# A change to a kernel

A Trainium2 kernel in raw Bass. Each change is traced through the code before it is run; then its result is given, and at the end why.

## The inputs

From the reference program:

~~~python
kernel_name = 'mk_decoder_preln_d1_seqx_r8_5bb291'
~~~

The reference program's inputs, by name, type and shape:

~~~text
x: float32 [8, 256, 128]
ctx_1024: float32 [8, 256, 128]
L0_attn_norm_w: float32 [128]
L0_attn_Wq: float32 [128, 1024]
L0_attn_Wkv: float32 [128, 2048]
L0_attn_Wout: float32 [1024, 128]
L0_attn_Wg: float32 [128, 16]
L0_ffn_Wg: float32 [128, 12]
L0_ffn_Wup: float32 [12, 128, 512]
L0_ffn_bup: float32 [12, 512]
L0_ffn_Wdown: float32 [12, 512, 128]
L0_ffn_bdown: float32 [12, 128]
~~~

## The kernel

This version passes the check below. Parts that the changes do not touch are left out, as marked.

~~~python
from contextlib import ExitStack
import numpy as np
import concourse.bass as bass
from concourse import mybir
F32 = mybir.dt.float32
F32R = mybir.dt.float32r
BF16 = mybir.dt.bfloat16
I32 = mybir.dt.int32
ALU = mybir.AluOpType
ACT = mybir.ActivationFunctionType
AX = mybir.AxisListType
P = 128
B, S, D = 8, 256, 128
T = S // P
NT = B * T
H, DH = 16, 64
PAIRS = H // 2
BLOCKS = 3
RH, RD = 16, 8
HALF = RH * RD * RD // 2
E, HID, TOPK = 12, 512, 3
HC = HID // P
N = B * S
SLOTS = 256
HALVES = SLOTS // P
UNITS = (N * TOPK + E * (P - 1)) // P
EARLY = -(-((B - 2) * S * TOPK - E * (SLOTS - 1)) // SLOTS)
SMALL = E - 1
NEXT = -(-((B - 1) * S * TOPK - E * (SLOTS - 1)) // SLOTS)
LATE = -(-(UNITS - HALVES * NEXT - SMALL) // HALVES)
BIG = NEXT + LATE
PLAIN = NEXT
# ... lines 33 to 39 stand in the diff
FOUT = 4
SCALE = DH ** -0.5
NEG = -3.0e38
FOUND = 3.0e38
LN_EPS = 1e-5
RMS_EPS = float(np.finfo(np.float32).eps)
# ... lines 46 to 50 left out
def retention_tables():
    half = RD // 2
    base = (np.arange(0, RD, 2, dtype=np.float32) + np.float32(0.4 * RD)) / np.float32(1.4 * RD)
    pos = np.arange(S, dtype=np.float32)
    scale = base[None, :] ** (pos / np.float32(512.0))[:, None]
# ... lines 56 to 58 left out
    decay = gamma.astype(np.float64)[None, :] ** np.arange(S)[:, None]
    sign = np.tile([-1.0, 1.0], half)
    out = []
    for s, g in ((scale, decay), (1.0 / scale, 1.0 / decay)):
        for f, w in ((np.cos(angle), np.ones(RD)), (np.sin(angle), sign)):
            t = np.repeat(f.astype(np.float64) * s, 2, axis=1) * w
            out.append((g[:, :, None] * t[:, None, :]).reshape(S, RH * RD))
    return np.stack(out).reshape(4, T, P, D).transpose(2, 0, 1, 3).astype(np.float32).copy()
def bc(ap, dim, n):
    shape = list(ap.shape)
    return ap.unsqueeze(dim).broadcast_to(shape[:dim] + [n] + shape[dim:])
def decoder(nc, x, ctx, norm_w, wq, wkv, wout, wg, f_wg, f_wup, f_bup, f_wdown, f_bdown, tables, out):
    with ExitStack() as stack:
        def sb(name, shape, dt=F32):
            return stack.enter_context(nc.sbuf_tensor(name, shape, dt))
        def bank(name):
            return stack.enter_context(nc.psum_tensor(name, [P, 512], F32))
        def sem(name):
            return stack.enter_context(nc.semaphore(name))
        x_all = sb("x_all", [P, NT, D])
        wq_sb = sb("wq_sb", [P, H * DH])
        wkv_sb = sb("wkv_sb", [P, 2 * H * DH])
        wout_sb = sb("wout_sb", [P, PAIRS, D])
# ... lines 82 to 84 left out
        tab = sb("tab", [P, 4, T, D])
        bup_sb = sb("bup_sb", [P, E, HC])
        bup_rows = sb("bup_rows", [E * HC, P])
        xT_hi = sb("xT_hi", [P, S], F32R)
        xT_lo = sb("xT_lo", [P, S], F32R)
        xN = sb("xN", [P, S])
        xN_hi = sb("xN_hi", [P, S], F32R)
        xN_lo = sb("xN_lo", [P, S], F32R)
        qk = sb("qk", [P, 2, S])
        ident = sb("ident", [P, P])
        pick16 = sb("pick16", [P, 2, P], BF16)
        mask16 = sb("mask16", [P, 2, 2, DH], BF16)
# ... lines 97 to 110 left out
        xrn = sb("xrn", [P, T, D])
        gexp = sb("gexp", [P, T, H])
        gate1 = sb("gate1", [P, T, H])
        gate = sb("gate", [P, T, H])
        v_sb = sb("v_sb", [P, T, H, DH])
        nmx = sb("nmx", [P, 2, 2, 2])
        p_sb = sb("p_sb", [P, 2, 2, BLOCKS * P])
# ... lines 118 to 124 stand in the diff
        bst = sb("bst", [P, T, 6])
        bmv = sb("bmv", [P, T, 2])
        brs = sb("brs", [P, T])
        brs3 = sb("brs3", [P, T])
        xn2 = sb("xn2", [P, T, D])
        xc3 = sb("xc3", [P, T, D])
        xn3 = sb("xn3", [P, T, D])
        xn3T = sb("xn3T", [P, S])
        ctx_b = sb("ctx_b", [P, T, D])
        kq1 = sb("kq1", [P, T, D])
        kq2 = sb("kq2", [P, T, D])
        kt = sb("kt", [P, T, D])
        qt = sb("qt", [P, T, D])
# ... lines 138 to 141 left out
        ret = sb("ret", [P, T, D])
# ... lines 143 to 157 left out
        filled = sb("filled", [P, E])
        place = sb("place", [P, T, E])
        slot1 = sb("slot1", [P, T, E])
        last3 = sb("last3", [P, T, MAX8])
        same = sb("same", [P, T, TOPK, E])
        samew = sb("samew", [P, T, TOPK, E])
# ... lines 164 to 170 stand in the diff
        more = sb("more", [P, E, N // SLOTS])
        more128 = sb("more128", [P, E, N // P])
        units = sb("units", [P, E])
        tiles_of = sb("tiles_of", [P, E])
        upto = sb("upto", [P, E, E])
        uptot = sb("uptot", [P, E, E])
# ... lines 177 to 180 left out
        landed = sb("landed", [P, DEPTH], I32)
# ... lines 182 to 189 left out
        base = sb("base", [P, E + 1])
        jump = sb("jump", [P, E])
        first_plan = sb("first_plan", [P, 2, EARLY], I32)
        next_plan = sb("next_plan", [P, 2, NEXT - EARLY], I32)
        plan = sb("plan", [P, 2, LATE], I32)
        small_plan = sb("small_plan", [P, 2, E], I32)
        pad_row = sb("pad_row", [P, E], I32)
        wup_all = sb("wup_all", [P, E, HID])
        wdn_all = sb("wdn_all", [P, E, HC, D])
        row_i = sb("row_i", [P, DEPTH, HALVES], I32)
        weight = sb("weight", [P, DEPTH, HALVES])
        bdn_sb = sb("bdn_sb", [P, E, D])
        with ExitStack() as first:
# ... lines 203 to 205 left out
            wv_hi, wv_lo = early("wv_hi", [P, H * DH]), early("wv_lo", [P, H * DH])
            wqk_hi, wqk_lo = early("wqk_hi", [P, 2, H * DH]), early("wqk_lo", [P, 2, H * DH])
        hT = sb("hT", [P, 2, HC, SLOTS])
        y_in = sb("y_in", [P, TOPK * FOUT * D])
        y_sb = sb("y_sb", [P, DEPTH, HALVES, D])
        wup_hi = sb("wup_hi", [P, 2, HID], F32R)
        wup_lo = sb("wup_lo", [P, 2, HID], F32R)
        xgT_hi = sb("xgT_hi", [P, 2, SLOTS], F32R)
        xgT_lo = sb("xgT_lo", [P, 2, SLOTS], F32R)
        xg = sb("xg", [P, DEPTH, HALVES, ROW])
        xgT_full = sb("xgT_full", [P, 2, SLOTS])
        y3 = [a[:, 0:TOPK * FOUT * D].rearrange("p (k n d) -> p k n d", k=TOPK, n=FOUT) for a in (
            wkv_sb, y_in,
            p_sb[:, :, :, :].rearrange("p a h k -> p (a h k)"), pT[:, :, :, :].rearrange("p a h k -> p (a h k)"))]
# ... lines 220 to 224 left out
        tb = [bank("tb_a"), bank("tb_b")]
        ob = bank("ob")
        xb = bank("xb")
        ffn_up = [[sc[:, 0, :], sc[:, 2, :]], tb]
        ffn_T = sc[:, 1, :]
        def halves(n):
            return HALVES if n < BIG else 1
# ... lines 232 to 240 left out
            if n < NEXT:
                return next_plan, n - EARLY
            return (plan, n - NEXT) if n < BIG else (small_plan, n - BIG)
        def state_bank(b, half):
            return ob if b == B - 1 and half else xb
        def ffn_out(n):
# ... lines 247 to 258 stand in the diff
        consts = sem("consts")
        consts_v = sem("consts_v")
        tables_ready = sem("tables_ready")
        pe_bup, a_bup, a_wqk = sem("pe_bup"), sem("a_bup"), sem("a_wqk")
        stat1 = sem("stat1")
        pe_S, pe_T, pe_PV, pe_Z, pe_XT, pe_G, pe_V, pe_OUT, pe_RET, pe_XN, pe_LG = (
            sem(n) for n in ("pe_S", "pe_T", "pe_PV", "pe_Z", "pe_XT", "pe_G", "pe_V", "pe_OUT",
                             "pe_RET", "pe_XN", "pe_LG"))
        v_nm, v_split, v_xlo, v_rg, v_norm, v_V, v_x1, v_x2, v_xn2, v_ret, v_xc3, v_xn3, v_lg, v_dl, v_xrn, v_chain = (
            sem(n) for n in ("v_nm", "v_split", "v_xlo", "v_rg", "v_norm", "v_V", "v_x1", "v_x2", "v_xn2", "v_ret", "v_xc3", "v_xn3",
                             "v_lg", "v_dl", "v_xrn", "v_chain"))
        a_P, a_PA, a_qk, a_hi_wv, a_PT, a_V, a_xT, a_xN, a_ge, a_xn3T, a_el = (
            sem(n) for n in ("a_P", "a_PA", "a_qk", "a_hi_wv", "a_PT", "a_V", "a_xT", "a_xN", "a_ge", "a_xn3T", "a_el"))
        a_kv, v_kv = sem("a_kv"), sem("v_kv")
        v_mean2, a_log1, a_guess1 = sem("v_mean2"), sem("a_log1"), sem("a_guess1")
        v_var, a_log, a_guess = sem("v_var"), sem("a_log"), sem("a_guess")
        p_kv, p_q, p_sum, p_ret, p_pack, p_keep, p_chain = (
            sem(n) for n in ("p_kv", "p_q", "p_sum", "p_ret", "p_pack", "p_keep", "p_chain"))
        pe_CNT, v_hit, v_filled, v_slot, v_pad, v_first, v_next, v_plan, v_fin = (sem(n) for n in ("pe_CNT", "v_hit", "v_filled", "v_slot", "v_pad", "v_first", "v_next", "v_plan", "v_fin"))
        f_row = sem("f_row")
# ... lines 279 to 284 stand in the diff
                return b[0] * per + (b[1] * per + k)
            return b * per + k
        def wait(eng, s, value):
            if not isinstance(value, int) or value > 0:
                eng.wait_ge(s, value)
        def back(b):
            return (b[0], b[1] - 1) if isinstance(b, tuple) else b - 1
        def after(b):
            return (b[0], b[1] + 1) if isinstance(b, tuple) else b + 1
        def tile_of(b, t):
            return (b[0] * T + (b[1] * T + t)) if isinstance(b, tuple) else b * T + t
# ... lines 296 to 302 left out
        def _(sp):
            x_v = x.rearrange("b (t p) d -> p (b t) d", p=P)
            sp.dma_start(x_all[:, 0:T, :], x_v[:, 0:T, :]).then_inc(ld_x, 16)
            sp.dma_start(wkv_sb[:, 0:H * DH], wkv[:, 0:H * DH]).then_inc(ld_wk, 16)
            sp.dma_start(wkv_sb[:, H * DH:], wkv[:, H * DH:]).then_inc(ld_wv, 16)
            sp.dma_start(x_all[:, T:NT, :], x_v[:, T:NT, :]).then_inc(ld_xs, 16)
            sp.dma_start(tab[:, :, :, :], tables).then_inc(ld_tab, 16)
            sp.dma_start(ctx_b[:, :, :], ctx[0].rearrange("(t p) d -> p t d", p=P)).then_inc(ld_ctx, 16)
# ... lines 311 to 324 stand in the diff
                if n >= DEPTH:
                    sp.wait_ge(f_row, n - DEPTH + 1)
                if n >= DEPTH and plain(n - DEPTH):
                    sp.wait_ge(f_T, n - DEPTH + 1)
                r = sp.value_load(table[0:1, 0, k:k + 1], min_val=0, max_val=E * CAP)
                if n == 0:
                    sp.wait_ge(pe_Z, B * PAIRS)
                    sp.wait_ge(dispatched, (1 + (B - 2) * T * TOPK) * 16)
                if n == EARLY:
# ... lines 334 to 350 stand in the diff
                    sp.wait_ge(v_plan, 2)
                load(n)
            sp.wait_ge(v_plan, 3)
            reached = [sp.value_load(landed[0:1, u:u + 1], min_val=results_before(BIG + (u - BIG) % DEPTH),
                                     max_val=results_before(TILES + (u - TILES) % DEPTH)) for u in range(DEPTH)]
            for u in range(DEPTH):
                sp.wait_ge(scattered[u], reached[u])
            y_v = ys.rearrange("(k n p) d -> p k n d", k=TOPK, p=P)
            for c in range(NT // FOUT):
                for k in range(TOPK):
                    n = slice(c * FOUT, (c + 1) * FOUT)
                    sp.dma_start(y3[c][:, k, :, :], y_v[:, k, n, :]).then_inc(ld_y[c], 16)
            out_v = out.rearrange("b (t p) d -> p (b t) d", p=P)
            for c in range(NT // FOUT):
                n = slice(c * FOUT, (c + 1) * FOUT)
                sp.wait_ge(f_out, c + 1)
                sp.dma_start(out_v[:, n, :], x_all[:, n, :]).then_inc(stored, 16)
            sp.wait_ge(stored, 16 * (NT // FOUT))
            for u in range(DEPTH):
                sp.wait_ge(scattered[u], results_before(TILES + (u - TILES) % DEPTH))
        @block.gpsimd
        def _(pool):
            pool.memset(ident[:, :], 0.0).then_inc(p_chain, 1)
            pool.wait_ge(p_chain, 1)
            pool.affine_select(out=ident[:, :], in_=ident[:, :], compare_op=ALU.not_equal, fill=1.0, base=0,
                               pattern=[[-1, P]], channel_multiplier=1).then_inc(consts, 1)
            pool.memset(pick16[0:DH, :, :], 0.0).then_inc(p_chain, 1)
            pool.memset(mask16[0:DH, :, :, :], 0.0).then_inc(p_chain, 1)
# ... lines 379 to 382 left out
            for n, start in ((0, 0), (1, DH - 1)):
                pool.affine_select(out=pick16[0:DH, n, :], in_=pick16[0:DH, n, :], compare_op=ALU.not_equal, fill=1.0, base=start,
                                   pattern=[[-1, P]], channel_multiplier=1).then_inc(p_chain, 1)
            pool.wait_ge(p_chain, 8)
            pool.affine_select(out=pick16[0:DH, 1, :], in_=pick16[0:DH, 1, :], compare_op=ALU.is_ge, fill=1.0, base=-DH,
                               pattern=[[1, P]], channel_multiplier=DH).then_inc(consts, 1)
            for n in range(2):
                pool.affine_select(out=mask16[0:DH, n, :, :], in_=mask16[0:DH, n, :, :], compare_op=ALU.is_ge, fill=NEG, base=-n,
                                   pattern=[[0, 2], [-1, DH]], channel_multiplier=1).then_inc(consts, 1)
            for m in (tri, tri16):
                pool.affine_select(out=m[:, :], in_=m[:, :], compare_op=ALU.is_ge, fill=0.0, base=0,
                                   pattern=[[1, P]], channel_multiplier=-1).then_inc(consts, 1)
            exact = dict(allow_small_or_imprecise_dtypes=True)
            pool.iota(region[:, :], [[CAP, E]], base=0, channel_multiplier=0, **exact).then_inc(tables_ready, 1)
            pool.iota(steps256[:, :], [[SLOTS, N // SLOTS]], base=0, channel_multiplier=0, **exact).then_inc(tables_ready, 1)
            pool.iota(steps128[:, :], [[P, N // P]], base=0, channel_multiplier=0, **exact).then_inc(tables_ready, 1)
            pool.iota(tau[:, :], [[1, LATE]], base=0, channel_multiplier=0, **exact).then_inc(tables_ready, 1)
# ... lines 400 to 410 stand in the diff
            LINKS = 3 + 1 + 3
            BASE = 8
            def rotate(b, link0, src, dst, which):
                c, s = tab[:, 2 * which], tab[:, 2 * which + 1]
                def pairs(a):
                    return a.rearrange("p t (n two) -> p t n two", two=2)
                pool.tensor_tensor(kq1[:, :, :], src[:, :, :], c, ALU.mult).then_inc(p_chain, 1)
                for a, o in ((0, 1), (1, 0)):
                    pool.tensor_tensor(pairs(kq2[:, :, :])[:, :, :, a], pairs(src[:, :, :])[:, :, :, o],
                                       pairs(s)[:, :, :, a], ALU.mult).then_inc(p_chain, 1)
                pool.wait_ge(p_chain, at(b, LINKS, BASE + link0 + 3))
                return pool.tensor_tensor(dst[:, :, :], kq1[:, :, :], kq2[:, :, :], ALU.add)
            def keys(b, at_b, link0):
                pool.wait_ge(ld_ctx, at(b, 16, 16))
                rotate(at_b, link0, ctx_b, kt, 1).then_inc(p_chain, 1)
            def outer(b):
                wait(pool, pe_RET, at(b, 4, 0))
                keys(b, b, 0)
                pool.wait_ge(p_chain, at(b, LINKS, BASE + 4))
                for t in range(T):
                    products(t, kv).then_inc(p_kv, 1)
            def first_outer():
                keys(0, 0, 0)
                pool.wait_ge(p_chain, BASE + 4)
                for t in range(T):
                    for half in range(2):
                        pool.wait_ge(v_nm, 2 * t + half + 3)
                        heads = slice(half * DH, (half + 1) * DH)
                        k = kt[:, t, heads].rearrange("p (h d) -> p h d", d=RD)
                        v = ctx_b[:, t, heads].rearrange("p (h e) -> p h e", e=RD)
                        ins = pool.tensor_tensor(kv[:, t, half, :].rearrange("p (h d e) -> p h d e", d=RD, e=RD),
                                                 bc(k, 3, RD), bc(v, 2, RD), ALU.mult)
                    ins.then_inc(p_kv, 1)
            def products(t, into):
                k = kt[:, t, :].rearrange("p (h d) -> p h d", h=RH)
                v = ctx_b[:, t, :].rearrange("p (h e) -> p h e", h=RH)
                o = into[:, t, :, :].rearrange("p a (h d e) -> p (a h) d e", d=RD, e=RD)
                return pool.tensor_tensor(o, bc(k, 3, RD), bc(v, 2, RD), ALU.mult)
# ... lines 449 to 464 left out
            def carry(n):
                return pool.tensor_tensor(spare_p[:, n:n + 1], tri[:, 0:1], tri[:, 0:1], ALU.mult)
            def pack(b):
                pool.wait_ge(v_xn3, at(b, 1, 1))
                wait(pool, dispatched, at(b, 16 * T * TOPK, 16))
                carry(0)
                for t in range(T):
                    ins = pool.tensor_copy(packed[:, t, :, 0:D], bc(xn3[:, t, :], 1, TOPK))
                ins.then_inc(p_pack, 1)
            def send(b, n):
                t, k = divmod(n, TOPK)
                pool.indirect_dma_start(
# ... lines 477 to 484 stand in the diff
            def keep(b):
                pool.wait_ge(v_x2, at(b, 1, 1))
                carry(2)
                pool.tensor_copy(x_all[:, bass.ds(tile_of(b, 0), T), :], x2b[:, :, :]).then_inc(p_keep, 1)
            def first_half(b, cur):
                begin(b)
                send(b, 0)
                pool.wait_ge(v_norm, at(cur, PAIRS, 1))
# ... lines 493 to 511 left out
            with pool.Fori(0, B - 3) as i:
# ... lines 513 to 520 left out
            products(0, kv_last).then_inc(p_kv, 1)
            keep(B - 2)
            products(1, kv_last).then_inc(p_kv, 1)
# ... lines 524 to 527 left out
            def scatter(n):
# ... lines 529 to 532 left out
                for a in range(halves(n)):
                    pool.indirect_dma_start(
                        out=ys, out_offset=bass.IndirectOffsetOnAxis(ap=row_i[:, u, a:a + 1], axis=0),
# ... lines 536 to 557 left out
        def _(act):
# ... lines 559 to 562 left out
            def high_q(c):
                act.activation(wqk_hi[:, 0, c], wq_sb[:, c], ACT.Copy, scale=SCALE).then_inc(a_wqk, 1)
            def high_k(c):
                act.activation(wqk_hi[:, 1, c], wkv_sb[:, c], ACT.Copy).then_inc(a_wqk, 1)
# ... lines 567 to 576 left out
            def xT_out(b):
                act.wait_ge(pe_XT, at(b, 1, 1))
                act.activation(xN[:, :], zb[:, S:2 * S], ACT.Copy, scale=normw_sb[:, 0:1])
                act.activation(xN_hi[:, :], zb[:, S:2 * S], ACT.Copy, scale=normw_sb[:, 0:1]).then_inc(a_xN, 1)
            def next_x(b):
# ... lines 582 to 584 left out
                act.activation(xT_hi[:, :], xN_hi[:, :], ACT.Copy)
                act.activation(xT_lo[:, :], xN_lo[:, :], ACT.Copy).then_inc(a_xT, 1)
            def qk_out(b, s):
                act.wait_ge(pe_Z, at(b, PAIRS, s + 1))
                act.activation(qk[:, :, :].rearrange("p h j -> p (h j)"), zb[:, :], ACT.Copy).then_inc(a_qk, 1)
            def probs(b, s):
                act.wait_ge(v_nm, at(b, PAIRS, s + 1))
                w = s % 2
                for h in (1, 0):
                    k, n = score_bank(w, h), score_place(w, h)
                    act.activation(p_sb[:, w, h, 0:P], sc[:, k, S:S + P], ACT.Exp, bias=nmx[:, w, 0, n:n + 1],
                                   accum_out=total[:, w, 0, h:h + 1])
                    act.activation(p_sb[:, w, h, P:3 * P], sc[:, k, 0:S], ACT.Exp, bias=nmx[:, w, 1, n:n + 1],
# ... lines 598 to 606 stand in the diff
                act.activation(v_sb[:, t, half * 8:half * 8 + 8, 0:DH], src[:, :].rearrange("p (h d) -> p h d", h=8), ACT.Copy).then_inc(a_V, 1)
            def kv_high(b, t):
                act.wait_ge(p_kv, at(b, T, t + 1))
                act.activation(kv_hi[:, t, :, :], kv[:, t, :, :], ACT.Copy).then_inc(a_kv, 1)
            def step(cur, prev, nxt, s):
                split = cur is not None and prev is not None and s == 2
# ... lines 613 to 620 left out
                elif cur is not None and nxt is not None:
                    qk_out(nxt, 0)
                if prev is not None and s == 7:
                    act.wait_ge(pe_XN, at(prev, 1, 1))
                    act.activation(xn3T[:, :], xb[:, 0:S], ACT.Copy).then_inc(a_xn3T, 1)
# ... lines 626 to 638 left out
                if cur is not None:
                    if s == 1:
                        v_out(cur, 2, xb, 0, 0)
                        v_out(cur, 4, tb[1], 1, 0)
# ... lines 643 to 659 left out
            for s in range(PAIRS):
                if s == 4:
                    act.wait_ge(pe_bup, 1)
                    act.activation(bup_sb[:, :, :].rearrange("p e c -> p (e c)"), xb[:, 0:E * HC], ACT.Copy).then_inc(a_bup, 1)
                    act.wait_ge(consts, 6)
                    act.wait_ge(consts_v, 1)
                    act.activation(tri_r[:, :], tri[:, :], ACT.Copy)
                    act.activation(ones_r[:, :], ones[:, :], ACT.Copy)
                step(0, None, 1, s)
                if s == 0:
                    act.wait_ge(ld_wv, 16)
                    act.activation(wv_hi[:, :], wkv_sb[:, H * DH:], ACT.Copy).then_inc(a_hi_wv, 1)
# ... lines 672 to 675 left out
            with act.Fori(0, B - 2) as i:
# ... lines 677 to 681 left out
            def gelu(n):
                for j in range(2):
                    act.wait_ge(f_up, 2 * n + j + 1)
                    w = halves(n) * P
                    for m in range(2):
                        c = 2 * j + m
                        ins = act.activation(hT[:, n % 2, c, 0:w], ffn_up[n % 2][j][:, m * w:(m + 1) * w],
                                             ACT.Gelu, bias=bup_sb[:, bass.ds(expert[n], 1), c:c + 1].rearrange("p a c -> p (a c)"))
                    ins.then_inc(f_gelu, 1)
            def up_high(n):
                table, k = place_of(n)
                if n == BIG:
# ... lines 694 to 700 stand in the diff
                    act.wait_ge(v_plan, 1)
                expert[n] = act.value_load(table[0:1, 1, k:k + 1], min_val=0, max_val=E - 1)
                if n < BIG:
                    act.activation(wup_full(n) if plain(n) else wup_hi[:, n % 2, :], wup_all[:, bass.ds(expert[n], 1), :].rearrange("p a n -> p (a n)"), ACT.Copy).then_inc(f_w, 1)
            def tokens_high(n):
                act.wait_ge(f_T, n + 1)
                to = xgT_full if plain(n) else xgT_hi
                act.activation(to[:, n % 2, 0:halves(n) * P], ffn_T[:, 0:halves(n) * P], ACT.Copy).then_inc(f_hi, 1)
# ... lines 709 to 728 left out
            act.activation(xn3T[:, :], xb[:, 0:S], ACT.Copy).then_inc(a_xn3T, 1)
# ... lines 730 to 735 left out
        def _(pe):
            pe.wait_ge(consts, 1)
            def x_T(b):
                pe.wait_ge(v_xrn, at(b, 1, 1))
                for t in range(T):
                    ins = pe.transpose(zb[:, S + t * P:S + (t + 1) * P], xrn[:, t, :], ident[:, :])
# ... lines 742 to 746 left out
            def qk_of(b, s, nxt):
# ... lines 748 to 755 left out
                wait(pe, a_qk, at(b, PAIRS, s))
                if s == 3:
                    pe.wait_ge(v_V, at(b, 2, 1))
                c = slice(s * P, (s + 1) * P)
                for n in range(2):
                    ins = split_product(zb[:, n * S:(n + 1) * S], (wqk_hi[:, n, c], wqk_lo[:, n, c]),
                                        (xT_hi[:, :], xT_lo[:, :]) if s else (xN_hi[:, :], xN_lo[:, :]), True)
                ins.then_inc(pe_Z, 1)
            def scores(b, s):
                w = s % 2
                wait(pe, a_P, at(b, PAIRS, s - 1))
# ... lines 767 to 769 left out
                for n in range(2):
                    for h in range(2):
                        if h and n == 0:
                            wait(pe, a_PA, at(b, PAIRS, s))
                        r = slice(h * DH, (h + 1) * DH)
                        pe.matmul(sc[:, score_bank(w, h), P:P + S].rearrange("p (a j) -> p a j", a=2)[:, :, n * DH:(n + 1) * DH],
                                  pick16[r, n, :], mask16[r, n, :, :], start=(n == 0), stop=False, skip_group_check=True)
                pe.wait_ge(a_qk, at(b, PAIRS, s + 1))
                for t, o, n in ((1, 0, S), (0, S, P)):
                    for h in range(2):
                        r = slice(h * DH, (h + 1) * DH)
                        ins = pe.matmul(sc[:, score_bank(w, h), o:o + n], qk[r, 0, t * P:(t + 1) * P], qk[r, 1, 0:n],
                                        start=False, stop=(t == 0), skip_group_check=True)
                ins.then_inc(pe_S, 1)
            def turn(b, s):
                pe.wait_ge(a_P, at(b, PAIRS, s + 1))
                wait(pe, a_PT, at(b, PAIRS, s))
                if s == 1:
                    pe.wait_ge(v_V, at(b, 2, 2))
# ... lines 789 to 800 stand in the diff
                wait(pe, v_norm, at(b, PAIRS, s))
                if s == 0:
                    pe.wait_ge(v_V, at(b, 2, 2))
                    pe.wait_ge(a_V, at(b, 2, 2))
                for t in range(T):
                    for h in range(2):
                        ins = pe.matmul(ob[h * DH:(h + 1) * DH, t * P:S], v_sb[:, t, 2 * s + h, :],
                                        pT[:, s % 2, h, t * S:(2 + t) * P], start=(t == 0), stop=(t == 1), skip_group_check=True)
                ins.then_inc(pe_PV, 1)
            def expert_biases():
                pe.wait_ge(ld_wo, 48)
                pe.wait_ge(a_V, 1)
                pe.transpose(xb[:, 0:E * HC], bup_rows[:, :], ident[0:E * HC, 0:E * HC]).then_inc(pe_bup, 1)
# ... lines 814 to 821 left out
            def values(b, prev):
                if b == 0:
                    pe.wait_ge(v_split, 7)
                plan = ((zb, 1, 1), (xb, 0, 0), (tb[0], 0, 1), (tb[1], 1, 0))
                for n, (dst, t, half) in enumerate(plan):
# ... lines 827 to 834 left out
                    c, k = slice(t * P, (t + 1) * P), slice(half * 512, half * 512 + 512)
                    split_product(dst[:, :], (xT_hi[:, c], xT_lo[:, c]), (wv_hi[:, k], wv_lo[:, k]), True).then_inc(pe_V, 1)
            def project(cur, b, pairs):
# ... lines 838 to 842 left out
                pe.wait_ge(v_norm, at(b, PAIRS, PAIRS))
                for s in pairs:
                    for t in range(T):
                        ins = pe.matmul(xb[:, t * P:(t + 1) * P], oT[:, s, t, :], wout_sb[:, s, :],
                                        start=(t == 0 and s == 0), stop=(s == PAIRS - 1), skip_group_check=True)
                return ins
            def state(b, t, half):
# ... lines 850 to 853 left out
                elif b != B - 1:
                    pe.wait_ge(v_ret, at(b, 4, n))
                elif n > 1:
                    pe.wait_ge(v_ret, at(b, 4, n - 1))
                if b == B - 1:
                    if n == 0:
                        pe.wait_ge(p_kv, at(b, T, T))
# ... lines 861 to 870 left out
            def ffn_in(b):
                pe.wait_ge(v_xc3, at(b, 1, 1))
                pe.wait_ge(v_ret, at(b, 4, 4))
                for t in range(T):
                    ins = pe.transpose(xb[:, t * P:(t + 1) * P], xc3[:, t, :], ident[:, :])
# ... lines 876 to 953 left out
            def up(n):
# ... lines 955 to 960 left out
                wait(pe, f_gelu, 2 * (n - 1))
# ... lines 962 to 975 left out
            def down(n):
                if n == 0:
                    pe.wait_ge(v_first, 1)
                    pe.wait_ge(ld_dn, E * 16)
# ... lines 980 to 988 left out
                wait(pe, f_y, n if n == 1 else n - 1)
# ... lines 990 to 1027 left out
        def _(dve):
# ... lines 1029 to 1031 left out
            dve.memset(base[:, E:E + 1], float(E * CAP))
# ... lines 1033 to 1036 left out
            dve.tensor_copy(pick16[DH:P, :, :], pick16[0:DH, :, :])
            dve.tensor_copy(mask16[DH:P, :, :, :], mask16[0:DH, :, :, :]).then_inc(consts_v, 1)
            def refine(link, out_, val, y, n):
                a, t = nwa[:, 0:n], nwt[:, 0:n]
                link(dve.scalar_tensor_tensor(a, y, -0.5, y, ALU.mult, ALU.mult))
                link(dve.scalar_tensor_tensor(t, a, 1.0, val, ALU.mult, ALU.mult))
                link(dve.scalar_tensor_tensor(out_, t, 1.5, y, ALU.add, ALU.mult))
# ... lines 1044 to 1056 left out
            def first_variance(k, a, z):
                dve.tensor_scalar(ms[:, a:z], mv[:, a:z, 1], 1.0 + RMS_EPS, LN_EPS * RMS_EPS, ALU.mult, ALU.add).then_inc(v_mean2, 1)
# ... lines 1059 to 1077 left out
            def norm_in(b):
                wait(dve, pe_XT, at(b, 1, 0))
                for t in range(T):
                    n = tile_of(b, t)
                    ins = dve.tensor_scalar(xrn[:, t, :], x_all[:, bass.ds(n, 1), :].rearrange("p a d -> p (a d)"),
                                            mv[:, bass.ds(n, 1), 0], rs1[:, bass.ds(n, 1)], ALU.subtract, ALU.mult)
                ins.then_inc(v_xrn, 1)
            def maxima(b, s):
                dve.wait_ge(pe_S, at(b, PAIRS, s + 1))
                w = s % 2
                dve.tensor_reduce(nmx[:, w, 0, :], sc[:, w:w + 2, S:S + P], AX.X, ALU.max, negate=True)
                dve.tensor_reduce(nmx[:, w, 1, :], sc[:, w:w + 2, 0:S], AX.X, ALU.max, negate=True).then_inc(v_nm, 1)
            def x_low(b):
                dve.wait_ge(a_xN, at(b, 1, 1))
                dve.tensor_tensor(xN_lo[:, :], xN[:, :], xN_hi[:, :], ALU.subtract).then_inc(v_xlo, 1)
            def ratio(b, s, link):
                if s == 0:
                    dve.wait_ge(a_ge, at(b, 1, 1))
                    link(dve.tensor_scalar(gate1[:, :, :], gexp[:, :, :], 1.0, None, ALU.add))
# ... lines 1097 to 1108 stand in the diff
            def centre(link, src, dst, variance):
                for t in range(T):
                    ins = dve.bn_stats(bst[:, t, :], src[:, t, :])
                link(ins, carry=True)
                for t in range(T):
                    ins = dve.bn_aggr(bmv[:, t, :], bst[:, t, :])
# ... lines 1115 to 1124 left out
            def first_residual(b, link):
                dve.wait_ge(pe_OUT, at(b, 1, 1))
                ins = dve.tensor_tensor(x1b[:, :, :], x_all[:, bass.ds(tile_of(b, 0), T), :],
                                        xb[:, 0:S].rearrange("p (t d) -> p t d", t=T), ALU.add)
# ... lines 1129 to 1134 left out
            def read_state(b, t, half):
# ... lines 1136 to 1142 left out
                dve.tensor_tensor(prod[:, half, :].rearrange("p (h e d) -> p h e d", h=8, e=RD),
                                  state_bank(b, half)[:, :].rearrange("p (h d e) -> p h e d", h=8, d=RD),
                                  bc(q, 2, RD), ALU.mult).then_inc(v_ret, 1)
            def add_state(t, half, link):
                link(dve.tensor_reduce(ret[:, t, half * 64:(half + 1) * 64], prod[:, half, :].rearrange("p (n d) -> p n d", d=RD), AX.X, ALU.add))
            def second_residual(b, link):
                dve.wait_ge(p_ret, at(b, 4, 4 if b != B - 1 else 2))
                for t in range(T):
                    ins = dve.scalar_tensor_tensor(x2b[:, t, :], ret[:, t, :], brs[:, t:t + 1], x1b[:, t, :], ALU.mult, ALU.add)
# ... lines 1152 to 1154 left out
            def scale_third():
                for t in range(T):
                    ins = dve.tensor_scalar(xn3[:, t, :], xc3[:, t, :], brs3[:, t:t + 1], None, ALU.mult)
                ins.then_inc(v_xn3, 1)
            def route_a(b, link):
                dve.wait_ge(pe_LG, at(b, 1, 1))
                dve.tensor_tensor(lg[:, :, 0:E], xb[:, 0:T * E].rearrange("p (t e) -> p t e", t=T),
                                  bc(brs3[:, :], 2, E), ALU.mult).then_inc(v_lg, 1)
# ... lines 1163 to 1167 left out
                dve.tensor_tensor(dl[:, :, :], lg[:, :, 0:E], bc(top[:, :, 0], 2, E), ALU.subtract).then_inc(v_dl, 1)
# ... lines 1169 to 1175 left out
            def route_b(b, link):
                dve.wait_ge(pe_CNT, at(b, 1, 1))
                link(dve.tensor_tensor(place[:, :, :], xb[:, 64:64 + T * E].rearrange("p (t e) -> p t e", t=T),
                                       bc(filled[:, :], 1, T), ALU.add))
                dve.tensor_tensor(slot1[:, :, :], place[:, :, :], hit[:, :, :], ALU.mult)
                dve.tensor_tensor(filled[:, :], filled[:, :], xb[:, 64 + T * E:64 + 3 * E], ALU.add).then_inc(v_filled, 1)
                dve.wait_ge(a_el, at(b, 1, 1))
                link(dve.tensor_tensor(hw[:, :, :], hit[:, :, :], el[:, :, :], ALU.mult))
                link(dve.tensor_reduce(es[:, :], hw[:, :, :], AX.X, ALU.add))
                link(dve.reciprocal(er[:, :], es[:, :]))
                dve.tensor_tensor(cwb[:, :, :], hw[:, :, :], bc(er[:, :], 2, E), ALU.mult)
            def route_c(b, link):
# ... lines 1188 to 1191 left out
                wait(dve, dispatched, at(b, 16 * T * TOPK, 16))
# ... lines 1193 to 1197 left out
                dve.tensor_reduce(packed[:, :, :, D + 1], samew[:, :, :, :], AX.X, ALU.add).then_inc(v_slot, 1)
# ... lines 1199 to 1252 left out
            def low_q(c):
                dve.scalar_tensor_tensor(wqk_lo[:, 0, c], wq_sb[:, c], SCALE, wqk_hi[:, 0, c], ALU.mult, ALU.subtract).then_inc(v_split, 1)
            def low_k(c):
                dve.tensor_tensor(wqk_lo[:, 1, c], wkv_sb[:, c], wqk_hi[:, 1, c], ALU.subtract).then_inc(v_split, 1)
            def first_rows_of(s):
                per = (NT - 2 * T) // 3
                if s == 1:
                    dve.wait_ge(a_hi_wv, 1)
                    dve.tensor_tensor(wv_lo[:, :], wkv_sb[:, H * DH:], wv_hi[:, :], ALU.subtract).then_inc(v_split, 1)
# ... lines 1262 to 1281 left out
            dve.wait_ge(tables_ready, 8)
            dve.tensor_copy(filled[:, :], region[:, :]).then_inc(v_filled, 1)
# ... lines 1284 to 1313 left out
            def early_plan(part, link):
# ... lines 1315 to 1323 left out
                if part == 2:
                    first_rows(link, whole[:, :], SLOTS)
                    experts_past(link, EARLY)
                    tile_rows(link, EARLY, first_plan, SLOTS).then_inc(v_first, 1)
            def later_plan(part, link):
# ... lines 1329 to 1336 left out
                if part == 2:
                    experts_past(link, NEXT - EARLY)
                    tile_rows(link, NEXT - EARLY, next_plan, SLOTS).then_inc(v_next, 1)
# ... lines 1340 to 1346 left out
            def late_plan(part, link):
                if part == 0:
                    link(dve.scalar_tensor_tensor(count[:, :], filled[:, :], float(-P), region[:, :], ALU.add, ALU.subtract))
                    link(dve.tensor_tensor(more[:, :, :], bc(count[:, :], 2, M), bc(steps256[:, :], 1, E), ALU.is_gt))
                    link(dve.tensor_reduce(whole[:, :], more[:, :, :], AX.X, ALU.add))
                    link(dve.tensor_tensor(tiles_of[:, :], whole[:, :], used[:, :], ALU.subtract))
                if part == 1:
                    tile_ends(link, tiles_of[:, :])
                    first_rows(link, whole[:, :], SLOTS)
                if part == 2:
                    experts_past(link, LATE)
                    tile_rows(link, LATE, plan, SLOTS).then_inc(v_plan, 1)
            def late_small_plan(part, link):
                if part == 0:
                    link(dve.tensor_tensor(count[:, :], filled[:, :], region[:, :], ALU.subtract))
                    link(dve.tensor_tensor(more128[:, :, :], bc(count[:, :], 2, N // P), bc(steps128[:, :], 1, E), ALU.is_gt))
                    link(dve.tensor_reduce(units[:, :], more128[:, :, :], AX.X, ALU.add))
                if part == 1:
                    take(link, LATE)
                    link(dve.scalar_tensor_tensor(tiles_of[:, :], used[:, :], float(-HALVES), units[:, :], ALU.mult, ALU.add))
# ... lines 1367 to 1377 left out
            def tiles_held(link):
# ... lines 1379 to 1381 left out
                for u in range(DEPTH):
                    j = (u - BIG) % DEPTH
                    ins = dve.tensor_scalar(landed[:, u:u + 1], held[:, j:j + 1], 16.0, float(results_before(BIG + j)), ALU.mult, ALU.add)
                ins.then_inc(v_plan, 1)
            expert = {}
            def tokens(n):
                u = n % DEPTH
                table, k = place_of(n)
                if not plain(n):
                    dve.wait_ge(f_hi, n + 1)
                    dve.tensor_tensor(xgT_lo[:, n % 2, :], ffn_T[:, 0:SLOTS], xgT_hi[:, n % 2, :], ALU.subtract)
# ... lines 1393 to 1400 left out
                expert[n] = dve.value_load(table[0:1, 1, k:k + 1], min_val=0, max_val=E - 1)
                if n >= BIG:
                    dve.wait_ge(f_up, 2 * (n - 1))
                    dve.tensor_copy(wup_full(n), wup_all[:, bass.ds(expert[n], 1), :].rearrange("p a n -> p (a n)")).then_inc(f_xg, 1)
                elif n >= PLAIN:
                    dve.wait_ge(f_w, n + 1)
                    dve.tensor_tensor(wup_lo[:, n % 2, :], wup_all[:, bass.ds(expert[n], 1), :].rearrange("p a n -> p (a n)"), wup_hi[:, n % 2, :], ALU.subtract).then_inc(f_xg, 1)
                if n >= DEPTH:
                    dve.wait_ge(scattered[u], results_before(n))
                a = slice(0, halves(n))
                if plain(n):
                    dve.wait_ge(ld_e[u], (n // DEPTH + 1) * 16)
                dve.tensor_copy(row_i[:, u, a], xg[:, u, a, D].bitcast(I32))
                dve.tensor_copy(weight[:, u, a], xg[:, u, a, D + 1]).then_inc(f_row, 1)
            def results(n):
                u = n % DEPTH
                if n == 0:
                    dve.wait_ge(ld_bd, 16)
                dve.wait_ge(f_dn, n + 1)
                h = halves(n)
                link(dve.tensor_tensor(y_sb[:, u, 0:h, :], ffn_out(n)[:, 0:h * D].rearrange("p (a d) -> p a d", a=h),
                                  bdn_sb[:, bass.ds(expert[n], 1), :].broadcast_to([P, h, D]), ALU.add))
                for a in range(h):
                    ins = dve.tensor_scalar(y_sb[:, u, a, :], y_sb[:, u, a, :], weight[:, u, a:a + 1], None, ALU.mult)
                ins.then_inc(f_y, 1)
            b = B - 1
            link = chain()
# ... lines 1428 to 1434 stand in the diff
            for s in range(2):
                step(None, b, None, b - 1, s, link)
            later_plan(0, link)
            first_residual(b, link)
            tokens(1)
            deviation(b, 0, link)
# ... lines 1441 to 1452 left out
            tokens(3)
            deviation(b, 1, link)
            route_a(b, link)
            choose(link)
            scale_third()
# ... lines 1458 to 1463 stand in the diff
            late_plan(0, link)
            for n in range(LAST_CHAIN + 1, TILES):
                if n + 1 < TILES:
                    tokens(n + 1)
                if n in (LAST_CHAIN + 1, LAST_CHAIN + 2):
# ... lines 1469 to 1479 left out
            for c in range(NT // FOUT):
                dve.wait_ge(ld_y[c], 16 * TOPK)
                n = slice(c * FOUT, (c + 1) * FOUT)
# ... lines 1483 to 1489 left out
def kernel(**inputs):
# ... lines 1491 to 1497 left out
    for name, a in arrays.items():
        args.append(nc.dram_tensor(name, a.shape, mybir.dt.from_np(a.dtype), kind="ExternalInput").ap())
    args.append(nc.dram_tensor("out_0", (B, S, D), F32, kind="ExternalOutput").ap())
# ... lines 1501 to 1503 left out
~~~

## The check

Each version is built for the chip and then run in the instruction-level simulator with its race detector on. The run must end, and the outputs must be finite and agree with the reference within bounds. A version can fail by a data race, a semaphore race, a deadlock, NaN or inf, wrong values, a read of memory that it has not written, or a refusal by the build. The simulator fills memory that was never written with NaN and refuses most reads of bytes that still belong to an earlier tile. The race detector takes semaphore waits and drains, with what follows from them, as order. Queue order serves between TensorE's matmuls and transposes, except in the row-tile case below; on another engine it does not order a compute instruction's write after an earlier compute instruction's read, whatever the distance. It also counts as data races, when nothing orders them, two engines on one PSUM bank and 32-partition quadrant, reads included; two matmuls from different row tiles of one tiling mode into one bank and quadrant; and two Pool instructions in which different Q7 cores both read or both write the same 16 partitions, the cores being counted from each operand's start partition. A wait on an engine's compute instruction covers its earlier compute instructions. Most reads of SBUF or PSUM bytes last written under another tensor's name are refused, padding included.

## Change 1, to the kernel above

~~~diff
--- before.py
+++ after.py
@@ -33,7 +33,7 @@
 TILES = BIG + SMALL
 DEPTH = 6
 CAP = N + SLOTS
-PAD = 2 * S + SLOTS
+PAD = P
 ROWS = E * CAP + SLOTS
 ROW = D + 2
 SKIP = 1 << 20
@@ -118,7 +118,9 @@
         pT = sb("pT", [P, 2, 2, (BLOCKS + 1) * P])
         total = sb("total", [P, 2, T, 2])
         rr = sb("rr", [P, T, 2])
-        rg = sb("rg", [P, 2, T, P])
+        rg = sb("rg", [P, T, P])
+        scales = sb("scales", [P, 2, 2, T])
+        scaleT = sb("scaleT", [P, 2, S])
         oT = sb("oT", [P, PAIRS, T, P])
         x1b = sb("x1b", [P, T, D])
         x2b = sb("x2b", [P, T, D])
@@ -164,7 +166,7 @@
         slot_i = sb("slot_i", [P, T, TOPK], I32)
         result_row = sb("result_row", [P, T, TOPK], I32)
         packed = sb("packed", [P, T, TOPK, ROW])
-        padding = sb("padding", [P, PAD // P, ROW])
+        padding = sb("padding", [P, HALVES, ROW])
         count = sb("count", [P, E])
         steps256 = sb("steps256", [P, N // SLOTS])
         steps128 = sb("steps128", [P, N // P])
@@ -247,12 +249,16 @@
             return ob if n > 1 and n % 2 == 0 else zb
         FIRST, SECOND, REST = slice(0, P), slice(P, 2 * P), slice(2 * P, H * DH)
         LAST_CHAIN = 3
+        UP_PART, DOWN_PART = E // 4, E // 3
+        def turned(b, s):
+            return isinstance(b, int) and b == B - 1 and s == PAIRS - 1
         def score_bank(w, h):
             return 1 if h else 2 * w
         def score_place(w, h):
             return score_bank(w, h) - w
         ld_x, ld_xs, ld_wq, ld_wk, ld_wv, ld_wo, ld_n, ld_g, ld_tab, ld_bd, ld_ctx, ld_up, ld_dn, stored = (
             sem(n) for n in ("ld_x", "ld_xs", "ld_wq", "ld_wk", "ld_wv", "ld_wo", "ld_n", "ld_g", "ld_tab", "ld_bd", "ld_ctx", "ld_up", "ld_dn", "stored"))
+        row_out, row_in = ([sem(f"{name}{w}") for w in range(2)] for name in ("row_out", "row_in"))
         ld_e = [sem(f"ld_e{u}") for u in range(DEPTH)]
         scattered = [sem(f"scattered{u}") for u in range(DEPTH)]
         dispatched, padded, ld_y = sem("dispatched"), sem("padded"), [sem(f"ld_y{c}") for c in range(NT // FOUT)]
@@ -279,6 +285,7 @@
         f_T, f_hi, f_w, f_xg, f_up, f_gelu, f_dn, f_y, f_out = (
             sem(n) for n in ("f_T", "f_hi", "f_w", "f_xg", "f_up", "f_gelu", "f_dn", "f_y", "f_out"))
         xs = nc.dram_tensor("tokens_by_expert", (ROWS, ROW), F32, kind="Internal").ap()
+        scale_rows = nc.dram_tensor("scale_rows", (2, 2, S), F32, kind="Internal").ap()
         ys = nc.dram_tensor("results_by_token", (TOPK * N, D), F32, kind="Internal").ap()
         def at(b, per, k):
             if isinstance(b, tuple):
@@ -311,14 +318,39 @@
             sp.dma_start(wout_sb[:, :, :], wout.rearrange("(c p) d -> p c d", p=P)).then_inc(ld_wo, 16)
             sp.dma_start(fwg_sb[:, :], f_wg).then_inc(ld_wo, 16)
             sp.dma_start(bup_rows[:, :], f_bup.rearrange("e (c p) -> (e c) p", p=P)).then_inc(ld_wo, 16)
-            sp.dma_start(bdn_sb[:, :, :], f_bdown.rearrange("(a e) d -> a e d", a=1).broadcast_to([P, E, D])).then_inc(ld_bd, 16)
-            sp.dma_start(wup_all[:, :, :], f_wup.rearrange("e d n -> d e n")).then_inc(ld_up, 16)
-            for e in range(E):
-                sp.dma_start(wdn_all[:, e, :, :], f_wdown[e].rearrange("(c p) d -> p c d", p=P)).then_inc(ld_dn, 16)
+            def scale_row(b, s):
+                w = s % 2
+                sp.wait_ge(v_rg, at(b, PAIRS, s + 1))
+                wait(sp, row_in[w], at(b, 32 * (PAIRS // 2), 32 * (s // 2)))
+                sp.dma_start(scale_rows[w].rearrange("h (t p) -> p h t", p=P), scales[:, w, :, :]).then_inc(row_out[w], 16)
+                sp.wait_ge(row_out[w], at(b, 16 * (PAIRS // 2), 16 * (s // 2 + 1)))
+                wait(sp, v_norm, at(b, PAIRS, s - 1))
+                for h in range(2):
+                    sp.dma_start(scaleT[h * DH:(h + 1) * DH, w, :], scale_rows[w, h:h + 1, :].broadcast_to([DH, S])).then_inc(row_in[w], 16)
+            def weights(s):
+                if s == 0:
+                    sp.dma_start(bdn_sb[:, :, :], f_bdown.rearrange("(a e) d -> a e d", a=1).broadcast_to([P, E, D])).then_inc(ld_bd, 16)
+                elif s < 5:
+                    e = slice((s - 1) * UP_PART, s * UP_PART)
+                    sp.dma_start(wup_all[:, e, :], f_wup[e].rearrange("e d n -> d e n")).then_inc(ld_up, 16)
+                else:
+                    for e in range((s - 5) * DOWN_PART, (s - 4) * DOWN_PART):
+                        sp.dma_start(wdn_all[:, e, :, :], f_wdown[e].rearrange("(c p) d -> p c d", p=P)).then_inc(ld_dn, 16)
             ctx_v = ctx.rearrange("b (t p) d -> b p t d", p=P)
-            with sp.Fori(0, B - 1) as i:
-                sp.wait_ge(p_kv, at((i, 1), T, 0))
-                sp.dma_start(ctx_b[:, :, :], ctx_v[bass.ds(i + 1, 1)].rearrange("a p t d -> p (a t) d")).then_inc(ld_ctx, 16)
+            for s in range(PAIRS):
+                scale_row(0, s)
+                weights(s)
+            with sp.Fori(0, B - 2) as i:
+                for s in range(PAIRS):
+                    scale_row((i, 1), s)
+                    if s == 2:
+                        sp.wait_ge(p_kv, at((i, 1), T, 0))
+                        sp.dma_start(ctx_b[:, :, :], ctx_v[bass.ds(i + 1, 1)].rearrange("a p t d -> p (a t) d")).then_inc(ld_ctx, 16)
+            for s in range(PAIRS - 1):
+                scale_row(B - 1, s)
+                if s == 2:
+                    sp.wait_ge(p_kv, (B - 1) * T)
+                    sp.dma_start(ctx_b[:, :, :], ctx_v[B - 1]).then_inc(ld_ctx, 16)
             def load(n):
                 u = n % DEPTH
                 table, k = place_of(n)
@@ -334,17 +366,18 @@
                     sp.wait_ge(dispatched, (1 + (B - 1) * T * TOPK) * 16)
                 if n == NEXT:
                     sp.wait_ge(dispatched, (1 + B * T * TOPK) * 16)
+                    sp.wait_ge(padded, E * 16)
                 sp.dma_start(xg[:, u, 0:halves(n), :], xs[bass.ds(r, halves(n) * P), :].rearrange("(a p) w -> p a w", p=P)).then_inc(ld_e[u], 16)
-            sp.wait_ge(v_pad, 1)
-            with sp.Fori(0, E) as i:
-                r = sp.value_load(pad_row[0:1, bass.ds(i, 1)], min_val=0, max_val=E * CAP - PAD)
-                sp.dma_start(xs[bass.ds(r, PAD), :].rearrange("(a p) w -> p a w", p=P), padding[:, :, :]).then_inc(padded, 16)
             sp.wait_ge(v_first, 1)
             for n in range(EARLY):
                 load(n)
             sp.wait_ge(v_next, 1)
             for n in range(EARLY, NEXT):
                 load(n)
+            sp.wait_ge(v_pad, 1)
+            with sp.Fori(0, E) as i:
+                r = sp.value_load(pad_row[0:1, bass.ds(i, 1)], min_val=0, max_val=E * CAP - PAD)
+                sp.dma_start(xs[bass.ds(r, PAD), :], padding[:, 0, :]).then_inc(padded, 16)
             sp.wait_ge(v_plan, 1)
             for n in range(NEXT, TILES):
                 if n == BIG - 1:
@@ -400,11 +433,11 @@
             pool.iota(result_row[:, :, :], [[P, T], [N, TOPK]], base=0, channel_multiplier=1).then_inc(tables_ready, 1)
             pool.memset(padding[:, :, 0:D], 0.0)
             pool.memset(padding[:, :, D + 1:ROW], 0.0).then_inc(tables_ready, 1)
-            pool.iota(padding[:, :, D:D + 1].bitcast(I32), [[0, PAD // P], [0, 1]], base=SKIP, channel_multiplier=0).then_inc(tables_ready, 1)
+            pool.iota(padding[:, :, D:D + 1].bitcast(I32), [[0, HALVES], [0, 1]], base=SKIP, channel_multiplier=0).then_inc(tables_ready, 1)
             pool.affine_select(out=upto[:, :, :], in_=upto[:, :, :], compare_op=ALU.is_ge, fill=0.0, base=0,
                                pattern=[[1, E], [-1, E]], channel_multiplier=0).then_inc(tables_ready, 1)
             pool.wait_ge(tables_ready, 7)
-            pool.dma_start(xs[E * CAP:ROWS, :].rearrange("(a p) w -> p a w", p=P), padding[:, 0:SLOTS // P, :]).then_inc(dispatched, 16)
+            pool.dma_start(xs[E * CAP:ROWS, :].rearrange("(a p) w -> p a w", p=P), padding[:, :, :]).then_inc(dispatched, 16)
             pool.memset(spare_p[:, :], 0.0)
             pool.wait_ge(ld_tab, 16)
             pool.wait_ge(v_split, 7)
@@ -477,8 +510,6 @@
                     out=xs, out_offset=bass.IndirectOffsetOnAxis(ap=slot_i[:, t, k:k + 1], axis=0),
                     in_=packed[:, t, k, :], in_offset=None).then_inc(dispatched, 16)
             def begin(b):
-                if b == B - 2:
-                    pool.wait_ge(padded, E * 16)
                 pool.wait_ge(v_slot, at(b, 1, 1))
                 pool.wait_ge(p_pack, at(b, 1, 1))
                 carry(1)
@@ -598,9 +629,10 @@
                                    accum_out=total[:, w, 1, h:h + 1]).then_inc(a_PA if h else a_P, 1)
             def pT_out(b, s):
                 act.wait_ge(pe_T, at(b, PAIRS, s + 1))
-                wait(act, v_norm, at(b, PAIRS, s - 1))
+                wait(act, pe_PV, at(b, PAIRS, s - 1))
+                n = (BLOCKS + turned(b, s)) * P
                 for h in range(2):
-                    ins = act.activation(pT[:, s % 2, h, :], tb[h][:, :], ACT.Copy)
+                    ins = act.activation(pT[:, s % 2, h, 0:n], tb[h][:, 0:n], ACT.Copy)
                 ins.then_inc(a_PT, 1)
             def v_out(b, n, src, t, half):
                 act.wait_ge(pe_V, at(b, 4, n))
@@ -694,7 +726,7 @@
                     act.wait_ge(v_plan, 2)
                 if n == 0:
                     act.wait_ge(v_first, 1)
-                    act.wait_ge(ld_up, 16)
+                    act.wait_ge(ld_up, 16 * (E // UP_PART))
                 if n == EARLY:
                     act.wait_ge(v_next, 1)
                 if n == NEXT:
@@ -789,12 +821,12 @@
                     pe.wait_ge(a_V, at(b, 2, 2))
                 for h in range(2):
                     for k in range(BLOCKS):
-                        pe.transpose(tb[h][:, k * P:(k + 1) * P], p_sb[:, s % 2, h, k * P:(k + 1) * P], ident[:, :])
-                if b == B - 1 and s == PAIRS - 1:
+                        ins = pe.transpose(tb[h][:, k * P:(k + 1) * P], p_sb[:, s % 2, h, k * P:(k + 1) * P], ident[:, :])
+                if turned(b, s):
                     turn_tokens(0)
-                pe.wait_ge(v_rg, at(b, PAIRS, s + 1))
-                for t in range(T):
-                    ins = pe.transpose(tb[t][:, BLOCKS * P:], rg[:, s % 2, t, :], ident[:, :])
+                    pe.wait_ge(v_rg, at(b, PAIRS, s + 1))
+                    for t in range(T):
+                        ins = pe.transpose(tb[t][:, BLOCKS * P:], rg[:, t, :], ident[:, :])
                 ins.then_inc(pe_T, 1)
             def weigh(b, s):
                 pe.wait_ge(a_PT, at(b, PAIRS, s + 1))
@@ -1097,12 +1129,20 @@
                     link(dve.reciprocal(gate[:, :, :], gate1[:, :, :]))
                 dve.wait_ge(a_P, at(b, PAIRS, s + 1))
                 link(dve.reciprocal(rr[:, :, :], total[:, s % 2, :, :]))
-                dve.tensor_tensor(rg[:, s % 2, :, :].rearrange("p t (h d) -> p t h d", h=2), bc(rr[:, :, :], 3, DH),
-                                  bc(gate[:, :, 2 * s:2 * s + 2], 3, DH), ALU.mult).then_inc(v_rg, 1)
+                g = gate[:, :, 2 * s:2 * s + 2]
+                if turned(b, s):
+                    dve.tensor_tensor(rg[:, :, :].rearrange("p t (h d) -> p t h d", h=2), bc(rr[:, :, :], 3, DH), bc(g, 3, DH), ALU.mult).then_inc(v_rg, 1)
+                    return
+                wait(dve, row_out[s % 2], at(b, 16 * (PAIRS // 2), 16 * (s // 2)))
+                dve.tensor_tensor(scales[:, s % 2, :, :], rr[:, :, :].rearrange("p t h -> p h t"), g.rearrange("p t h -> p h t"), ALU.mult).then_inc(v_rg, 1)
             def scale_out(b, s):
                 dve.wait_ge(pe_PV, at(b, PAIRS, s + 1))
-                dve.tensor_tensor(oT[:, s, :, :], ob[:, 0:S].rearrange("p (t i) -> p t i", t=T),
-                                  pT[:, s % 2, :, BLOCKS * P:], ALU.mult).then_inc(v_norm, 1)
+                if turned(b, s):
+                    by = pT[:, s % 2, :, BLOCKS * P:]
+                else:
+                    dve.wait_ge(row_in[s % 2], at(b, 32 * (PAIRS // 2), 32 * (s // 2 + 1)))
+                    by = scaleT[:, s % 2, :].rearrange("p (t i) -> p t i", t=T)
+                dve.tensor_tensor(oT[:, s, :, :], ob[:, 0:S].rearrange("p (t i) -> p t i", t=T), by, ALU.mult).then_inc(v_norm, 1)
             def v_out(b, n, src, t, half):
                 dve.wait_ge(pe_V, at(b, 4, n))
                 dve.tensor_copy(v_sb[:, t, half * 8:half * 8 + 8, 0:DH], src[:, :].rearrange("p (h d) -> p h d", h=8)).then_inc(v_V, 1)
@@ -1428,7 +1468,6 @@
             for s in range(2, PAIRS):
                 if s == 2:
                     dve.wait_ge(v_filled, B - 1)
-                    dve.tensor_copy(pad_row[:, :], filled[:, :]).then_inc(v_pad, 1)
                 step(b, b - 1, None, None, s, link)
                 if s in (2, 3, 5):
                     early_plan((2, 3, 5).index(s), link)
@@ -1458,6 +1497,7 @@
             results(1)
             route_b(b, link)
             route_c(b, link)
+            dve.tensor_copy(pad_row[:, :], filled[:, :]).then_inc(v_pad, 1)
             later_plan(3, link)
             tokens(4)
             results(2)
~~~

### Trace

1. Diff in order.
- PAD goes 768 to 128.
- rg loses its parity dim; scales [P,2,2,T] and scaleT [P,2,S] are new.
- padding shrinks from 6 to 2 row blocks.
- UP_PART=3, DOWN_PART=4 and turned(b,s) are new, true only for int b=7, s=7.
- Semaphores row_out[2] and row_in[2], and DRAM scale_rows (2,2,256), are new.
- SP: scale_row per pair, weights spread over batch 0, the ctx load inside the pair loops, pad writes moved after load(NEXT-1), and a padded wait at load(NEXT).
- Pool: padding iota and tail DMA resized; the padded wait in begin(B-2) removed.
- ACT: pT_out waits pe_PV instead of v_norm and copies 384 columns (512 if turned); the ld_up wait becomes 64.
- PE: the rg transpose and v_rg wait remain only in the turned pair.
- DVE: ratio writes scales, scale_out reads scaleT, and the pad_row copy moves after route_c.

2. Padding size: are 128 rows enough? late_plan counts `filled - P - region > 256k`, so an expert with 256m+r rows calls for m big tiles if r<=128, else m+1. A big tail has r>128 and lacks at most 127 rows. A small tail in a small tile lacks at most 127. Unused tiles go to E*CAP, where the resized DMA still writes 256 rows (2 blocks). Sizes agree for these tiles.

3. Tiles before NEXT: do they need padding? EARLY = ceil((4608-3060)/256) = 7 and NEXT = ceil((5376-3060)/256) = 10. E*(SLOTS-1) is subtracted, which counts full tiles only; the lines forming `whole` for them are left out. Under that reading rows 0..255 of each tile are real and the dispatched waits cover them. Pad rows start at filled, past every full tile, so the pad DMAs touch neither these loads nor rows still being scattered for batch 7. That disjointness also serves for the removed begin wait. Bounds: filled <= region+2048, plus 128 < CAP=2304.

4. Pad reads and order. load(10) waits `padded, E * 16` = 192, exactly the 12 DMAs; later loads follow on the same SP stream. pad_row reads filled after route_b's linked hw, es and er operations. The link waits fall on instructions after the filled write, so they cover it. SP's view of the padding tile comes through DVE's tables_ready wait.

5. Does SP stall in a cycle? load(9) needs f_row>=4, from tokens(3), before route_a. DVE then needs results(1), using tiles 0 and 1, and route_b/route_c, none needing a load after 9. v_pad follows, before v_plan. No cycle in the printed lines.

6. row handshake, w=0. Batch 0, s=0: v_rg>=1, no row_in wait, store, row_out>=16, two loads give row_in=32; scale_out waits 32. s=2: DVE waits row_out[0]>=16 before rewriting scales; SP waits row_in[0]>=32, stores, waits row_out>=32, then v_norm>=1, meaning scale_out(0) has read scaleT. Batch 3, s=4: row_in wait 128*3+64=448, row_out wait 64*3+48=240, v_norm>=27, which is scale_out(3,2). DVE wants 480. Batch 7, s=6: row_in 896+96=992, then v_norm>=61, scale_out(7,4). Batch 7, s=7 is skipped by both sides.

7. Can a partial count satisfy row_in? Two DMAs share it, but each wait asks for the full total of everything issued. The next pair cannot be issued before scale_out of the same parity passed its own wait. DMA ordering likewise rests on waits: the Trainium skill, "DMA: Bandwidth & Descriptors", says a dependent DMA must wait on the first one's completion semaphore, and `sp.wait_ge(row_out[w], ...)` does that for scale_rows.

8. Values. scales[p,h,t] = rr[p,t,h]*gate[p,t,2s+h]. The store puts it at row h, column t*128+p. The load broadcasts row h to partitions 64h..64h+63, matching ob's `h * DH` rows and t,i columns. All 512 floats are written, so no NaN. The DRAM side has 4-byte runs; the same page describes a non-contiguous last dim as one descriptor per element, which is slow but legal, with 512 of them.

9. pT_out: its overwritten columns 0:384 are read only by weigh now. `wait(act, pe_PV, at(b, PAIRS, s - 1))` covers weigh(s-2). pT_out writes columns 384:512 only in the turned pair, and its scale_out reads them after pe_PV. In ordinary pairs tb's last 128 columns are not copied. Good.

10. PE's v_rg wait is gone. What did it protect? rg is now written once. sc banks: scores(s) waits a_P and a_PA, and those follow v_nm. total: probs(s) follows v_nm(s+1), issued after ratio(s-2) in either natural order.

11. rr: ratio(s+1)'s reciprocal writes what ratio(s)'s multiply reads, and queue order does not order that on DVE. With maxima(s+1) issued after ratio(s), the chain is v_nm to probs to a_P, which ratio(s+1) awaits. With scale_out(s) before ratio(s+1), row_in covers v_rg(s). Only an order with neither would leave it open. DVE's step body is left out, so no fault can be drawn from it. gate's next write sits behind the gate1 link.

12. ctx loads: batch b=1..6 loads ctx[b] at s=2 after p_kv>=2b, and batch 7 after 14; ld_ctx reaches 16(b+1). outer(b-1) needs pe_RET of batch b-2, produced while b-1 is current. It does not appear to need pairs past 2 of batch b, though Pool's loop body is left out. load(0) now follows scale_row(7,6), needing ratio(7,6) and v_norm>=61. PE needs tile 0 only in turn(7,7), so that does not close a loop.

13. Weights: s=1..4 issue 4 wup parts, 64, matching `16 * (E // UP_PART)`. s=5..7 issue 12 wdn DMAs, matching E*16. DVE's later wup_all reads follow f_w or f_up, so ACT's wait covers them.

14. Space per partition: rg -1024, scales +32, scaleT +2048, padding -2080; the total falls by 1024 bytes. scale_out has one PSUM and one SBUF input, legal on VectorE.

15. Weighing: the counts and layout close. The riskiest new access is scaleT, closed by `dve.wait_ge(row_in[s % 2], ...)` for the read and SP's v_norm wait for the rewrite. What remains is rr's order and Pool's placement of outer in unseen lines. The forecast is a pass.

Verdict before the run: it passes the check (chance of passing: 77 in 100).

### Result

The version was refused by the build.

~~~text
ValueError: Your last dimension for scale_rows ap.ap=[[1, 128], [128, 4]] isn't contiguous! This results in O(n) DMAs for 1 element each. Fix or silence with `dma_start(..., allow_slow_non_contiguous=True)` or `with nc.allow_non_contiguous_dma(reason=...)`, which add [1, 1] padding
  line 1541, in kernel: decoder(nc, *args)
  line 309, in decoder: @block.sync
  line 341, in _: scale_row(0, s)
  line 325, in scale_row: sp.dma_start(scale_rows[w].rearrange("h (t p) -> p h t", p=P), scales[:, w, :, :]).then_inc(row_out[w], 16)
~~~

## Trying a fix

The message refuses the destination of the store in `scale_row`. `scale_rows[w]` has rows of S = 256 floats, one per `h`. The view `"h (t p) -> p h t"` gives `p` step 1 and count 128, `t` step 128 and count 2, and `h` step 256 and count 2. The last two merge into `[128, 4]`, so the last dimension steps 128 elements and every float is a transfer of its own. Step 8 saw these 4-byte runs but called them legal. A repair can make the stored last dimension contiguous without the silencing flag. Ordering each DRAM row as `(p t)` gives `t` step 1, matching `scales`, and leaves the broadcast load of whole rows contiguous. The reader then has to undo that order: `scale_out` must view `scaleT` as `(i t)`. The other new DMAs printed keep a last step of 1.

~~~diff
--- before.py
+++ after.py
@@ -323,5 +323,5 @@
                 sp.wait_ge(v_rg, at(b, PAIRS, s + 1))
                 wait(sp, row_in[w], at(b, 32 * (PAIRS // 2), 32 * (s // 2)))
-                sp.dma_start(scale_rows[w].rearrange("h (t p) -> p h t", p=P), scales[:, w, :, :]).then_inc(row_out[w], 16)
+                sp.dma_start(scale_rows[w].rearrange("h (p t) -> p h t", p=P), scales[:, w, :, :]).then_inc(row_out[w], 16)
                 sp.wait_ge(row_out[w], at(b, 16 * (PAIRS // 2), 16 * (s // 2 + 1)))
                 wait(sp, v_norm, at(b, PAIRS, s - 1))
@@ -1142,5 +1142,5 @@
                 else:
                     dve.wait_ge(row_in[s % 2], at(b, 32 * (PAIRS // 2), 32 * (s // 2 + 1)))
-                    by = scaleT[:, s % 2, :].rearrange("p (t i) -> p t i", t=T)
+                    by = scaleT[:, s % 2, :].rearrange("p (i t) -> p t i", t=T)
                 dve.tensor_tensor(oT[:, s, :, :], ob[:, 0:S].rearrange("p (t i) -> p t i", t=T), by, ALU.mult).then_inc(v_norm, 1)
             def v_out(b, n, src, t, half):
~~~

The store's DRAM pattern becomes `p` step 2, `h` step 256, `t` step 1, so the refused dimension is contiguous in runs of two floats. Position 2p + t of row `h` holds `scales[p, h, t]`, and the new view reads 2i + t for output `(t, i)`, so the values agree. Sizes, counts and waits do not change. The remaining risk is a fault that the early refusal hid, chiefly the order of `rr` and the placement of waits in left-out step bodies. Chance of passing: 77 in 100.

The patched version passed the check.

The run confirms that the patched store builds and that the check passes, though not on a chip. The pass rests on the left-out step bodies as well: the race detector found no race on `rr` in them, but the printed lines do not show which wait orders it. The patch cures the fault for the check: the pattern itself changed, no flag was added, and no wait was added. It gives up the row's `(t p)` order, so `scale_out` reads `scaleT` at step 2. The store keeps 256 short runs of two floats.

## Why change 1 failed

In raw Bass the builder raises on a DRAM pattern whose last dimension is not contiguous unless the call or an enclosing context opts in. That rule comes from the message. The Trainium skill's "DMA: Bandwidth & Descriptors" gives the cost, one descriptor per element, and advises a rearrangement with a contiguous last dimension. Before the change no such store existed: `rg` was transposed on TensorE into `tb` and copied into `pT`, so the scales never went through DRAM.

On a chip. The build refuses this version, so no program exists and nothing reaches a chip.

The trace in hindsight. Step 8 went wrong. Its layout argument holds, but it noted that "The DRAM side has 4-byte runs" and closed with "slow but legal". Legality was taken from a page that gives a cost and advice, and whether the builder accepts such a pattern without an opt-in was not asked. The printed call carries no flag, and its rearrange leaves `t`, not the unit-step `p`, last. Step 15 then ranked the access to `scaleT` as the riskiest and passed over the store that feeds it.

Steps 6 and 7 hold on recount: waits on `row_in` ask for the full total issued so far. The space sum of step 14 holds too. Steps 1 and 2 call the tail DMA resized, which is false but harmless: the old `padding[:, 0:SLOTS // P, :]` was already two blocks, so the DMA writes 256 rows before and after. The patched version keeps those counts and waits, and changes only the order of the floats within a row and the view that reads them.

To carry over. For each new `dma_start` whose DRAM side is rearranged, write out the [step, count] list after merging dims. If the last step is above 1, this builder refuses the pattern in raw Bass without an explicit opt-in; look for a row order that both the store and its reader can use with a contiguous last dim, and change the reader's view to match.
